# A change to a kernel

A Trainium2 kernel in raw Bass. Each change is traced through the code before it is run; then its result is given, and at the end why.

## The inputs

The reference program's inputs, by name, type and shape:

~~~text
x: float32 [8, 256, 256]
ctx_1024: float32 [8, 256, 256]
g_xattn: float32 [1]
g_ffn: float32 [1]
L0_xattn_Wq: float32 [256, 256]
L0_xattn_Wk: float32 [256, 256]
L0_xattn_Wv: float32 [256, 256]
L0_ffn_Wg: float32 [8, 256]
L0_ffn_W1: float32 [8, 512, 256]
L0_ffn_b1: float32 [8, 512]
L0_ffn_A1: float32 [8, 16, 256]
L0_ffn_B1: float32 [8, 512, 16]
L0_ffn_W2: float32 [8, 256, 512]
L0_ffn_b2: float32 [8, 256]
L0_ffn_A2: float32 [8, 16, 512]
L0_ffn_B2: float32 [8, 256, 16]
L0_ffn_W3: float32 [8, 512, 256]
L0_ffn_b3: float32 [8, 512]
L0_ffn_A3: float32 [8, 16, 256]
L0_ffn_B3: float32 [8, 512, 16]
~~~

## The kernel

This version passes the check below. Parts that the changes do not touch are left out, as marked.

~~~python
from contextlib import ExitStack
import numpy as np
import concourse.bass as bass
from concourse import mybir
F32 = mybir.dt.float32
F32R = mybir.dt.float32r
BF16 = mybir.dt.bfloat16
I32 = mybir.dt.int32
U32 = mybir.dt.uint32
ALU = mybir.AluOpType
ACT = mybir.ActivationFunctionType
AX = mybir.AxisListType.X
P = 128
B, S, D = 8, 256, 256
E, HID, R, K = 8, 512, 16, 2
TOK = B * S
NJ = TOK // P
CH = D // P
HC = HID // P
TPB = S // P
NT_SLOTS = TOK * K // P + E - 1
XBUF = 4
KJ = K * NJ
EPS = 1e-5
GAMMA = 0.96875
KINDS = 3
WCOL = CH * HID
# ... lines 28 to 34 stand in the diff
C_TILE = C_HI + KJ
C_E = C_TILE + NT_SLOTS
C_P = C_E + E
C_PAD = C_P + 1
C_END = C_PAD + 1
# ... lines 40 to 45 stand in the diff
        def sb(stack, name, shape, dt=F32):
            return stack.enter_context(nc.sbuf_tensor(name, shape, dt))
        def sem(name):
            return whole.enter_context(nc.semaphore(name))
        bank = [whole.enter_context(nc.psum_tensor(f"bank{i}", [P, 512], F32)) for i in range(8)]
        WH = sb(whole, "WH", [P, E * KINDS * WCOL], F32R)
        WL = sb(whole, "WL", [P, E * KINDS * WCOL], BF16)
        ident = sb(whole, "ident", [P, P])
        cst = sb(whole, "cst", [P, C_END])
        tg = sb(whole, "tg", [P, 2])
        M2 = sb(whole, "M2", [P, NJ, K])
# ... lines 57 to 67 stand in the diff
        xn = sb(early, "xn", [P, TPB, D])
        xnT = sb(early, "xnT", [P, CH, S])
        xn2 = [sb(early, f"xn2_{p}", [P, TPB, D]) for p in range(2)]
        xn2T = sb(early, "xn2T", [P, CH, S])
        qT = sb(early, "qT", [P, 2, S])
        kT = sb(early, "kT", [P, 2, S])
        v = [sb(early, f"v{p}", [P, TPB, D]) for p in range(2)]
# ... lines 75 to 101 stand in the diff
        CNT = sb(route, "CNT", [P, E, NJ]); INC = sb(route, "INC", [P, E, NJ])
        ti = sb(route, "ti", [P, E], I32); ts = sb(route, "ts", [P, E], I32)
        nt = sb(route, "nt", [P, E]); tend = sb(route, "tend", [P, E]); base = sb(route, "base", [P, E])
        one8 = sb(route, "one8", [P, E])
        Z = sb(route, "Z", [P, E, NJ]); PO = sb(route, "PO", [P, E, NJ])
        PK = sb(route, "PK", [P, K, E, NJ]); pos = sb(route, "pos", [P, K, NJ])
        posi = sb(route, "posi", [P, KJ], I32); sli = sb(route, "sli", [P, KJ], I32)
        tli = sb(route, "tli", [P, KJ], I32)
        slf = sb(route, "slf", [P, KJ]); tlf = sb(route, "tlf", [P, KJ])
# ... lines 111 to 122 left out
        xh = [sb(tiles, f"xh{p}", [P, D], F32R) for p in range(2)]
        xl = [sb(tiles, f"xl{p}", [P, D], F32R) for p in range(2)]
        xb = [sb(tiles, f"xb{p}", [P, D], BF16) for p in range(2)]
        sl = sb(tiles, "sl", [P, HID]); g = sb(tiles, "g", [P, HID])
        gh = sb(tiles, "gh", [P, HID], F32R); gl = sb(tiles, "gl", [P, HID], F32R)
        gb = sb(tiles, "gb", [P, HID], BF16)
        ys = [sb(tiles, f"ys{p}", [P, D]) for p in range(2)]
        yk = [[sb(tiles, f"yk{p}{k}", [P, TPB, D]) for k in range(K)] for p in range(2)]
        tiles.close()
# ... lines 132 to 148 stand in the diff
        s_top, s_two = sem("s_top"), sem("s_two")
        s_r = sem("s_r")
        s_braw, s_bzero, s_b = sem("s_braw"), sem("s_bzero"), sem("s_b")
        s_H, s_rank, s_at, s_slots = sem("s_H"), sem("s_rank"), sem("s_at"), sem("s_slots")
        s_routed, s_e2, s_dl = sem("s_routed"), sem("s_e2"), sem("s_dl")
        s_X2 = sem("s_X2")
        s_gi, s_si = sem("s_gi"), sem("s_si")
        s_xg = [sem(f"s_xg{q}") for q in range(XBUF)]
        s_xT, s_xh, s_xl, s_xb = sem("s_xT"), sem("s_xh"), sem("s_xl"), sem("s_xb")
        s_h1, s_h3, s_silu, s_g = sem("s_h1"), sem("s_h3"), sem("s_silu"), sem("s_g")
        s_gT, s_gh, s_gl, s_gb = sem("s_gT"), sem("s_gh"), sem("s_gl"), sem("s_gb")
        s_y, s_ys = sem("s_y"), sem("s_ys")
        s_scat = [sem(f"s_scat{p}") for p in range(2)]
        s_yk = [sem(f"s_yk{p}") for p in range(2)]
# ... lines 163 to 169 stand in the diff
            with engine.Fori(1, B // 2) as r:
                for u in range(2):
                    step(2 * r + u, u, True, True, True)
            step(B, 0, False, True, True)
            step(B + 1, 1, False, False, True)
        def tile_steps(engine, step):
            turns = (NT_SLOTS - XBUF - (XBUF - 1)) // XBUF
            for i in range(XBUF):
                step(i, i, i == 0, True)
            with engine.Fori(1, turns + 1) as r:
                for q in range(XBUF):
                    step(XBUF * r + q, q, False, True)
            for i in range(XBUF * (turns + 1), NT_SLOTS):
                step(i, i % XBUF, False, i + 1 < NT_SLOTS)
        def half(s, u):
            return (s - u) // 2
        def pos_wait(eng, sm, val):
            if not isinstance(val, int) or val > 0:
# ... lines 188 to 234 stand in the diff
            for slot in range(3):
                sp.dma_start(braw[32 * slot:32 * slot + E, :], biases).then_inc(s_braw, 16)
            sp.dma_start(X2[:], x2_d.rearrange("(j p) d -> p j d", p=P)).then_inc(s_X2, 16)
            sp.wait_ge(s_scat[0], 16 * ((NT_SLOTS + 1) // 2))
            sp.wait_ge(s_scat[1], 16 * (NT_SLOTS // 2))
            def load(b, p):
                for k in range(K):
                    sp.dma_start(yk[p][k][:], y_d[bass.ds(k * TOK + b * S, S), :].rearrange("(t p) d -> p t d", p=P)
                                 ).then_inc(s_yk[p], 16)
            def store(b):
                sp.wait_ge(s_fin, b + 1)
                settle(sp)
                sp.dma_start(out[b].rearrange("(t p) d -> p t d", p=P), X2[:, bass.ds(b * TPB, TPB), :]).then_inc(s_outd, 16)
            load(0, 0)
            load(1, 1)
            with sp.Fori(0, B // 2 - 1) as r:
                for p in range(2):
                    store(2 * r + p)
                    load(2 * r + p + 2, p)
            store(B - 2)
            store(B - 1)
            sp.wait_ge(s_outd, 16 * B)
# ... lines 257 to 274 stand in the diff
                for t in range(TPB):
                    for c in range(CH):
                        last = nc.tensor.transpose(pT[:, c * S + t * P:c * S + (t + 1) * P], src[:, t, c * P:(c + 1) * P],
# ... lines 278 to 283 stand in the diff
                    for m in range(2):
                        for c in range(CH):
# ... lines 286 to 291 stand in the diff
                    for kb in range(TPB):
                        o, n = kb * S, S - kb * P
                        for m in range(2):
                            last = nc.tensor.matmul(pS[:, o:o + n], kT[:, m, kb * P:(kb + 1) * P], qT[:, m, kb * P:S],
# ... lines 296 to 309 stand in the diff
                    pe.wait_ge(s_v, s)
                    pos_wait(pe, s_x2, s - 1)
                    nc.tensor.matmul(pO[:, 0:D], ret[:, 0:P], vv[:, 0, :], start=True, stop=True)
                    nc.tensor.matmul(pO[:, D:2 * D], ret[:, P:2 * P], vv[:, 0, :], start=True, stop=False)
# ... lines 314 to 345 stand in the diff
            nc.tensor.matmul(pK[:, 0:P], tri[:], Hf, start=True, stop=True)
            nc.tensor.matmul(pQ[:, 0:P], ones[:], Hf, start=True, stop=True).then_inc(s_rank, 1)
            for kj in range(KJ):
                if kj % (KJ // 4) == 0:
                    pe.wait_ge(s_at, kj // (KJ // 4) + 1)
                last = nc.tensor.matmul(pV[:, 0:3 * NT_SLOTS], BS[:, kj, :], AT[:, kj].rearrange("p a i -> p (a i)"),
# ... lines 352 to 363 left out
            def up(dst, i, p, e, kind, sig):
                if kind == 0:
                    pos_wait(pe, s_silu, i)
# ... lines 367 to 375 left out
                last.then_inc(sig, 1)
# ... lines 377 to 381 left out
            def down(i, e):
                pos_wait(pe, s_ys, i)
# ... lines 384 to 394 left out
            def tile(i, q, first, more):
# ... lines 396 to 403 left out
                if not first:
                    down(i - 1, expert(i - 1))
            pe.wait_ge(s_routed, 1)
            pe.wait_ge(s_b, 1)
            x_transposes(0, 0)
            tile_steps(pe, tile)
            g_transposes(NT_SLOTS - 1)
# ... lines 411 to 453 stand in the diff
            pX, pH1, pG = bank[0], bank[1], bank[3]
            def x_parts(i, p):
                act.wait_ge(s_xT, i + 1)
                pos_wait(act, s_h3, i - 1)
                nc.scalar.activation(xh[p][:], pX[:, 0:D], ACT.Copy).then_inc(s_xh, 1)
                nc.scalar.activation(xb[p][:], pX[:, 0:D], ACT.Copy).then_inc(s_xb, 1)
            def g_parts(i):
                act.wait_ge(s_gT, i + 1)
                pos_wait(act, s_y, i)
                nc.scalar.activation(gh[:], pG[:, :], ACT.Copy).then_inc(s_gh, 1)
                act.wait_ge(s_gh, i + 1)
                nc.scalar.activation(gb[:], gh[:].bitcast(F32), ACT.Copy).then_inc(s_gb, 1)
            def tile(i, q, first, more):
# ... lines 467 to 469 left out
                if not first:
                    g_parts(i - 1)
                act.wait_ge(s_h1, i + 1)
                pos_wait(act, s_g, i)
                nc.scalar.activation(sl[:], pH1[:, :], ACT.Silu).then_inc(s_silu, 1)
            act.wait_ge(s_routed, 1)
            x_parts(0, 0)
            tile_steps(act, tile)
# ... lines 478 to 521 stand in the diff
            for slot in range(3):
                part = SEL[32 * slot:32 * slot + E, :, :]
                nc.gpsimd.affine_select(out=part, in_=part, compare_op=ALU.not_equal, fill=1.0, base=0,
                                        pattern=[[-1, E], [0, P]], channel_multiplier=1).then_inc(s_bzero, 1)
            pool.wait_ge(s_bzero, 5)
            pool.wait_ge(s_braw, 48)
            nc.gpsimd.tensor_copy(bhi[:], braw[:]).then_inc(s_bzero, 1)
            nc.gpsimd.tensor_copy(B3[:], braw[:]).then_inc(s_bzero, 1)
            pool.wait_ge(s_bzero, 7)
            nc.gpsimd.tensor_tensor(braw[:], braw[:], bhi[:], ALU.subtract).then_inc(s_bzero, 1)
            pool.wait_ge(s_bzero, 8)
            nc.gpsimd.tensor_copy(bmid[:], braw[:]).then_inc(s_bzero, 1)
            pool.wait_ge(s_bzero, 9)
            nc.gpsimd.tensor_copy(B3[32:64, :], braw[32:64, :]).then_inc(s_bzero, 1)
            pool.wait_ge(s_bzero, 10)
            nc.gpsimd.tensor_tensor(B3[64:96, :], braw[64:96, :], bmid[64:96, :], ALU.subtract).then_inc(s_b, 1)
            pool.wait_ge(s_b, 1)
            def gather(i, q):
                pos_wait(pool, s_xT, i - XBUF + 1)
# ... lines 541 to 543 left out
                nc.gpsimd.tensor_copy(gi[p][:], gidx[:, bass.ds(i, 1)]).then_inc(s_gi, 1)
# ... lines 545 to 549 left out
            def scatter(i, p):
                if not isinstance(i, int) or i >= 2:
                    pool.wait_ge(s_scat[p], 16 * half(i, p))
                nc.gpsimd.tensor_copy(si[p][:], sidx[:, bass.ds(i, 1)]).then_inc(s_si, 1)
# ... lines 554 to 562 left out
            def tile(i, q, first, more):
                if not isinstance(i, int) or i + XBUF - 1 < NT_SLOTS:
                    gather(i + (XBUF - 1), (q + XBUF - 1) % XBUF)
                if not first:
                    scatter(i - 1, (q + 1) % 2)
            tile_steps(pool, tile)
# ... lines 569 to 582 stand in the diff
                    last = nc.vector.tensor_tensor(dst[:], bankt[:, :].rearrange("p (m t) -> p m t", m=2), t, ALU.mult)
                last.then_inc(sig, 1)
            def stats(src, st, mv, sig, n):
                for t in range(TPB):
                    last = nc.vector.bn_stats(st[:, t, :], src[:, t, :])
                last.then_inc(s_ln, 1)
                dve.wait_ge(s_ln, n + 1)
                settle(dve)
# ... lines 591 to 646 stand in the diff
                    nc.vector.tensor_copy(L8[:], pL[:, 0:TPB * E].rearrange("p (t e) -> p t e", t=TPB)).then_inc(s_L, 1)
                    dve.wait_ge(s_L, b + 1)
                    settle(dve)
                    for t in range(TPB):
# ... lines 651 to 653 left out
                    settle(dve)
                    for t in range(TPB):
                        last = nc.vector.max_index(I8[:, t, :], M8[:, t, :], L8[:, t, :])
                    last.then_inc(s_top, 1)
                    dve.wait_ge(s_top, 2 * b + 2)
# ... lines 659 to 665 stand in the diff
                done[0] += 1
                ins.then_inc(s_r, 1)
                dve.wait_ge(s_r, done[0])
# ... lines 669 to 675 stand in the diff
            nc.vector.memset(one8[:], 1.0)
            then(nc.vector.tensor_copy(idxf[:], I2[:].rearrange("p j k -> p k j")))
            for k in range(K):
                last = nc.vector.tensor_tensor(OH[:, k], col(C_E, E).unsqueeze(2).to_broadcast([P, E, NJ]),
                                               idxf[:, k].unsqueeze(1).to_broadcast([P, E, NJ]), ALU.is_equal)
            then(last)
            nc.vector.tensor_tensor(H[:], OH[:, 0], OH[:, 1], ALU.add).then_inc(s_H, 1)
# ... lines 683 to 731 left out
            nc.vector.scalar_tensor_tensor(sidx[:], nh[:], col(C_PAD, 1), val[:], ALU.mult, ALU.add).then_inc(s_routed, 1)
            pX, pH3, pG, pY = bank[0], bank[2], bank[3], bank[4]
            def x_rest(i, p):
                dve.wait_ge(s_xh, i + 1)
                dve.wait_ge(s_xb, i + 1)
                nc.vector.tensor_tensor(xl[p][:], pX[:, 0:D], xh[p][:].bitcast(F32), ALU.subtract).then_inc(s_xl, 1)
            def g_rest(i):
                dve.wait_ge(s_gh, i + 1)
                nc.vector.tensor_tensor(gl[:], pG[:, :], gh[:].bitcast(F32), ALU.subtract).then_inc(s_gl, 1)
            def product(i):
                dve.wait_ge(s_silu, i + 1)
                dve.wait_ge(s_h3, i + 1)
                nc.vector.tensor_tensor(g[:], pH3[:, :], sl[:], ALU.mult).then_inc(s_g, 1)
            def result(i, p):
                dve.wait_ge(s_y, i + 1)
                if not isinstance(i, int) or i >= 2:
                    dve.wait_ge(s_scat[p], 16 * half(i, p))
                nc.vector.tensor_copy(ys[p][:], pY[:, 0:D]).then_inc(s_ys, 1)
# ... lines 750 to 775 left out
def shape_tables():
    f = np.float32
    base = (np.arange(0, D, 2, dtype=f) + f(0.4 * D)) / f(1.4 * D)
    at = np.arange(S, dtype=f)
    scale = np.power(base[None, :], (at[:, None] / f(512.0))).astype(f)
    freqs = (f(1.0) / np.power(f(10000.0), np.arange(D // 2, dtype=f) / f(D // 2))).astype(f)
    angle = (at[:, None] * freqs[None, :]).astype(f)
    sin, cos = np.sin(angle).astype(f), np.cos(angle).astype(f)
    inv = f(1.0) / scale
    tabs = np.stack([cos * scale, sin * scale, cos * inv, sin * inv], 0)
# ... lines 786 to 792 stand in the diff
    c[:, C_TRI:C_TRI + P] = p[:, None] < p[None, :]
    c[:, C_IOTA:C_IOTA + P] = p[None, :]
    c[:, C_SEG:C_SEG + P] = (p % NJ != 0)[None, :]
    c[:, C_HI:C_HI + KJ] = np.arange(KJ)[None, :]
    c[:, C_TILE:C_TILE + NT_SLOTS] = np.arange(NT_SLOTS)[None, :]
    c[:, C_E:C_E + E] = np.arange(E)[None, :]
# ... lines 799 to 801 left out
def kernel(**inputs):
    import concourse.bacc as bacc
    from concourse.bass_utils import run_bass_kernel_spmd
    a = {k: np.asarray(v) for k, v in inputs.items()}
    order = np.concatenate([np.arange(0, D, 2), np.arange(1, D, 2)])
    chunks = lambda w: w.reshape(-1, P, w.shape[-1]).transpose(1, 0, 2).reshape(P, -1)
    qkv = np.stack([chunks(a["L0_xattn_Wq"].T[:, order]), chunks(a["L0_xattn_Wk"].T[:, order]),
                    chunks(a["L0_xattn_Wv"].T)], 1)
# ... lines 810 to 817 stand in the diff
        "ctxT": a["ctx_1024"].transpose(0, 2, 1).reshape(B, CH, P, S).transpose(0, 2, 1, 3),
        "wqkv": qkv.reshape(P, 3, CH, D),
        "tables": tabs,
        "mask": mask,
        "gates_in": np.broadcast_to(np.concatenate([a["g_xattn"], a["g_ffn"]])[None, :], (P, 2)),
        "w_all": w_all,
        "lora": lora,
        "biases": np.concatenate([f("b1"), f("b3"), f("b2")], 1),
# ... lines 826 to 836 left out
~~~

## The check

Each version is built for the chip and then run in the instruction-level simulator with its race detector on. The run must end, and the outputs must be finite and agree with the reference within bounds. A version can fail by a data race, a semaphore race, a deadlock, NaN or inf, wrong values, a read of memory that it has not written, or a refusal by the build. The simulator fills memory that was never written with NaN and refuses most reads of bytes that still belong to an earlier tile.

## Change 1, to the kernel above

~~~diff
--- before.py
+++ after.py
@@ -28,7 +28,9 @@
 UNITS = 2 * KINDS
 UC = WCOL // 2
 LCOL = D + HID
-LROWS = 3 * 32
+LROWS = 3 * R
+NSTAGE = 4
+BROWS = 3 * 32
 BCOL = 2 * HID + D
 C_TRI, C_IOTA, C_SEG = 0, P, 2 * P
 C_HI = 3 * P
@@ -40,6 +42,7 @@
 def flamingo(nc, x, ctxT, wqkv, tables, mask, gates_in, w_all, lora, biases, wgT, ident_in, consts, out):
     xn2_d = nc.dram_tensor("xn2_rows", (TOK, D), F32, kind="Internal").ap()
     x2_d = nc.dram_tensor("x2_rows", (TOK, D), F32, kind="Internal").ap()
+    lora_d = nc.dram_tensor("lora_parts", (3, E * R, KINDS * LCOL), F32, kind="Internal").ap()
     y_d = nc.dram_tensor("y_rows", (K * TOK, D), F32, kind="Internal").ap()
     whole = ExitStack()
     with whole:
@@ -57,11 +60,10 @@
         I2 = sb(whole, "I2", [P, NJ, K])
         early = ExitStack()
         tab = sb(early, "tab", [P, 4, S])
-        msk = sb(early, "msk", [P, 3 * P])
+        msk = sb(early, "msk", [P, 2 * P])
         wq = sb(early, "wq", [P, 3, CH, D])
         wg = sb(early, "wg", [P, CH, E])
         gin = sb(early, "gin", [P, 2])
-        eps_t = sb(early, "eps_t", [P, 1])
         xs = [sb(early, f"xs{p}", [P, TPB, D]) for p in range(2)]
         x2 = [sb(early, f"x2_{p}", [P, TPB, D]) for p in range(2)]
         cx = [sb(early, f"cx{p}", [P, CH, S]) for p in range(2)]
@@ -75,27 +77,28 @@
         ret = sb(early, "ret", [P, 3 * P])
         tA = sb(early, "tA", [P, 2, S])
         tB = sb(early, "tB", [P, 2, S])
-        stage = [sb(early, f"stage{i}", [P, UC]) for i in range(3)]
-        LR = sb(early, "LR", [LROWS, LCOL])
-        LS = sb(early, "LS", [LROWS, LCOL], F32R)
+        stage = [sb(early, f"stage{i}", [P, UC]) for i in range(NSTAGE)]
+        LS = [sb(early, f"LS{i}", [LROWS, LCOL], F32R) for i in range(2)]
         st1 = sb(early, "st1", [P, TPB, 6]); mv1 = sb(early, "mv1", [P, TPB, 2])
-        sd1 = sb(early, "sd1", [P, TPB]); rs1 = sb(early, "rs1", [P, TPB])
+        eps_t = sb(early, "eps_t", [P, 1])
+        sd1 = sb(early, "sd1", [P, TPB]); sd2 = sb(early, "sd2", [P, TPB])
+        rs1 = sb(early, "rs1", [P, TPB]); nm1 = sb(early, "nm1", [P, TPB])
         st2 = sb(early, "st2", [P, TPB, 6]); mv2 = sb(early, "mv2", [P, TPB, 2])
-        sd2 = sb(early, "sd2", [P, TPB]); rs2 = sb(early, "rs2", [P, TPB])
+        rs2 = sb(early, "rs2", [P, TPB]); nm2 = sb(early, "nm2", [P, TPB])
         L8 = sb(early, "L8", [P, TPB, E])
         M8 = sb(early, "M8", [P, TPB, 8])
         I8 = sb(early, "I8", [P, TPB, 8], U32)
         early.close()
-        SEL = sb(whole, "SEL", [LROWS, E, P], BF16)
-        B3 = sb(whole, "B3", [LROWS, BCOL], BF16)
+        SEL = sb(whole, "SEL", [BROWS, E, P], BF16)
+        B3 = sb(whole, "B3", [BROWS, BCOL], BF16)
         X2 = sb(whole, "X2", [P, NJ, D])
         gate = sb(whole, "gate", [P, K, NJ])
         gidx = sb(whole, "gidx", [P, NT_SLOTS], U32)
         sidx = sb(whole, "sidx", [P, NT_SLOTS], U32)
         eid = sb(whole, "eid", [1, NT_SLOTS], I32)
         route = ExitStack()
-        braw = sb(route, "braw", [LROWS, BCOL]); bmid = sb(route, "bmid", [LROWS, BCOL], BF16)
-        bhi = sb(route, "bhi", [LROWS, BCOL], BF16)
+        braw = sb(route, "braw", [BROWS, BCOL]); bmid = sb(route, "bmid", [BROWS, BCOL], BF16)
+        bhi = sb(route, "bhi", [BROWS, BCOL], BF16)
         tri = sb(route, "tri", [P, P], BF16); ones = sb(route, "ones", [P, P], BF16)
         idxf = sb(route, "idxf", [P, K, NJ])
         OH = sb(route, "OH", [P, K, E, NJ], BF16); H = sb(route, "H", [P, E, NJ], BF16)
@@ -132,17 +135,17 @@
         s_waited = sem("s_waited")
         s_tab, s_gin, s_cst = sem("s_tab"), sem("s_gin"), sem("s_cst")
         s_xload, s_ctx = [sem(f"s_xload{p}") for p in range(2)], [sem(f"s_ctx{p}") for p in range(2)]
-        s_stage = [sem(f"s_stage{i}") for i in range(3)]
-        s_lraw, s_lzero = sem("s_lraw"), sem("s_lzero")
-        s_store = sem("s_store")
+        s_stage = [sem(f"s_stage{i}") for i in range(NSTAGE)]
+        s_lraw, s_lhi, s_lpart, s_lstore = sem("s_lraw"), sem("s_lhi"), sem("s_lpart"), sem("s_lstore")
+        s_ls = [sem(f"s_ls{i}") for i in range(2)]
+        s_store = [sem(f"s_store{p}") for p in range(2)]
         s_eps, s_tg = sem("s_eps"), sem("s_tg")
-        s_lhi, s_lfix = sem("s_lhi"), sem("s_lfix")
         s_unit, s_add, s_wh, s_wl = sem("s_unit"), sem("s_add"), sem("s_wh"), sem("s_wl")
         s_kproj, s_vproj, s_qproj = sem("s_kproj"), sem("s_vproj"), sem("s_qproj")
         s_krot, s_qrot, s_kT, s_qT, s_v = sem("s_krot"), sem("s_qrot"), sem("s_kT"), sem("s_qT"), sem("s_v")
         s_scores, s_ret, s_out, s_x2 = sem("s_scores"), sem("s_ret"), sem("s_out"), sem("s_x2")
-        s_mv1, s_sd1, s_xn, s_xnTp, s_xnT = sem("s_mv1"), sem("s_sd1"), sem("s_xn"), sem("s_xnTp"), sem("s_xnT")
-        s_mv2, s_sd2, s_xn2, s_xn2Tp, s_xn2T = (sem("s_mv2"), sem("s_sd2"), sem("s_xn2"), sem("s_xn2Tp"),
+        s_mv1, s_sd1, s_nm1, s_xn, s_xnTp, s_xnT = sem("s_mv1"), sem("s_sd1"), sem("s_nm1"), sem("s_xn"), sem("s_xnTp"), sem("s_xnT")
+        s_mv2, s_sd2, s_nm2, s_xn2, s_xn2Tp, s_xn2T = (sem("s_mv2"), sem("s_sd2"), sem("s_nm2"), sem("s_xn2"), sem("s_xn2Tp"),
                                                  sem("s_xn2T"))
         s_logit, s_L = sem("s_logit"), sem("s_L")
         s_ln = sem("s_ln")
@@ -163,7 +166,9 @@
         s_sum, s_fin = sem("s_sum"), sem("s_fin")
         s_outd = sem("s_outd")
         block = whole.enter_context(nc.Block())
-        pK, pQ, pV, pT, pS, pO, pW, pL = bank
+        pK, pQ, pV, pT, pS, pO = bank[:6]
+        pW = bank[6:8]
+        pL = pS[:, 3 * P:3 * P + TPB * E]
         def batch_steps(engine, step):
             for s in (0, 1):
                 step(s, s % 2, True, s >= 1, False)
@@ -188,47 +193,82 @@
                 eng.wait_ge(sm, val)
         def settle(eng):
             eng.sem_inc(s_waited, 1)
+        lspace = lambda e: WH[:, e * KINDS * WCOL:e * KINDS * WCOL + KINDS * LCOL]
+        lraw = lspace(E - 1).bitcast(F32)
+        lpart = [lspace(E - 2 - i) for i in range(3)]
+        lA = [(k * LCOL, k * LCOL + (D if k < 2 else HID)) for k in range(KINDS)]
+        lB = [(lA[k][1], (k + 1) * LCOL) for k in range(KINDS)]
         w_dst = lambda t, e, m: t[:, bass.ds((e * UNITS + m) * UC, UC)]
         @block.sync
         def _(sp):
+            sp.sem_inc(s_store[0], 32)
+            sp.sem_inc(s_store[1], 32)
+            def load_x(t, u):
+                pos_wait(sp, s_x2, t - 1)
+                settle(sp)
+                if not isinstance(t, int) or t >= 2:
+                    sp.wait_ge(s_store[1 - u], 32 * ((t + u) // 2))
+                    settle(sp)
+                sp.dma_start(xs[u][:], x[t]).then_inc(s_xload[u], 16)
+            def load_ctx(t, u):
+                pos_wait(sp, s_vproj, t - 1)
+                settle(sp)
+                sp.dma_start(cx[u][:], ctxT[t]).then_inc(s_ctx[u], 16)
+            def load_units(s, u, kind):
+                i = s * KINDS + kind
+                lb = (u * KINDS + kind) % 2
+                pos_wait(sp, s_unit, 2 * i - 2)
+                if isinstance(i, int) and i == 0:
+                    sp.wait_ge(s_lstore, 48)
+                settle(sp)
+                for slot in range(3):
+                    sp.dma_start(LS[lb][slot * R:(slot + 1) * R, :].bitcast(F32),
+                                 lora_d[slot, bass.ds(s * R, R), kind * LCOL:(kind + 1) * LCOL]).then_inc(s_ls[lb], 16)
+                for m in (2 * kind, 2 * kind + 1):
+                    pos_wait(sp, s_wl, s * UNITS + m - NSTAGE + 1)
+                    settle(sp)
+                    b = (u * UNITS + m) % NSTAGE
+                    sp.dma_start(stage[b][:], w_all[s, m]).then_inc(s_stage[b], 16)
+            sp.dma_start(gin[:], gates_in).then_inc(s_gin, 16)
+            load_x(0, 0)
+            sp.dma_start(cx[0][:], ctxT[0]).then_inc(s_ctx[0], 16)
             sp.dma_start(wq[:], wqkv).then_inc(s_tab, 16)
+            sp.dma_start(ident[:], ident_in).then_inc(s_tab, 16)
             sp.dma_start(tab[:], tables).then_inc(s_tab, 16)
             sp.dma_start(msk[:], mask).then_inc(s_tab, 16)
             sp.dma_start(wg[:], wgT).then_inc(s_tab, 16)
-            sp.dma_start(ident[:], ident_in).then_inc(s_tab, 16)
-            sp.dma_start(gin[:], gates_in).then_inc(s_gin, 16)
+            def turn(t, u):
+                more = not isinstance(t, int) or t < B
+                units = not isinstance(t, int) or t <= B
+                done = not isinstance(t, int) or t >= 2
+                q = u
+                if more:
+                    load_ctx(t, u)
+                if units:
+                    load_units(t - 1, 1 - u, 0)
+                if more:
+                    load_x(t, u)
+                if done:
+                    rows = bass.ds((t - 2) * S, S)
+                    sp.wait_ge(s_x2, t - 1)
+                    settle(sp)
+                    sp.dma_start(x2_d[rows, :].rearrange("(t p) d -> p t d", p=P), x2[q][:]).then_inc(s_store[q], 16)
+                if units:
+                    load_units(t - 1, 1 - u, 1)
+                    load_units(t - 1, 1 - u, 2)
+                if done:
+                    sp.wait_ge(s_xn2, t - 1)
+                    settle(sp)
+                    sp.dma_start(xn2_d[rows, :].rearrange("(t p) d -> p t d", p=P), xn2[q][:]).then_inc(s_store[q], 16)
+            turn(1, 1)
+            with sp.Fori(1, B // 2) as r:
+                for u in range(2):
+                    turn(2 * r + u, u)
+            turn(B, 0)
+            turn(B + 1, 1)
             sp.dma_start(cst[:], consts).then_inc(s_cst, 16)
-            sp.wait_ge(s_lzero, 1)
-            def step(s, u, one, two, three):
-                if one:
-                    pos_wait(sp, s_vproj, s - 1)
-                    settle(sp)
-                    sp.dma_start(cx[u][:], ctxT[s]).then_inc(s_ctx[u], 16)
-                    pos_wait(sp, s_x2, s - 1)
-                    settle(sp)
-                    sp.dma_start(xs[u][:], x[s]).then_inc(s_xload[u], 16)
-                    for m in range(UNITS):
-                        n = s * UNITS + m
-                        if m % 2 == 0:
-                            i = s * KINDS + m // 2
-                            pos_wait(sp, s_lfix, 2 * i)
-                            settle(sp)
-                            for slot in range(3):
-                                sp.dma_start(LR[32 * slot:32 * slot + R, :], lora[s, m // 2]).then_inc(s_lraw, 16)
-                        pos_wait(sp, s_wl, n - 2)
-                        settle(sp)
-                        sp.dma_start(stage[m % 3][:], w_all[s, m]).then_inc(s_stage[m % 3], 16)
-                if three:
-                    b = s - 2
-                    sp.wait_ge(s_x2, b + 1)
-                    settle(sp)
-                    sp.dma_start(x2_d[bass.ds(b * S, S), :].rearrange("(t p) d -> p t d", p=P), x2[u][:]).then_inc(s_store, 16)
-                    sp.wait_ge(s_xn2, b + 1)
-                    settle(sp)
-                    sp.dma_start(xn2_d[bass.ds(b * S, S), :].rearrange("(t p) d -> p t d", p=P), xn2[u][:]).then_inc(s_store, 16)
-                    sp.wait_ge(s_store, 32 * (b + 1))
-                    settle(sp)
-            batch_steps(sp, step)
+            for q in range(2):
+                sp.wait_ge(s_store[q], 32 * (B // 2 + 1))
             sp.wait_ge(s_wl, E * UNITS)
             sp.wait_ge(s_L, B)
             sp.wait_ge(s_bzero, 1)
@@ -257,18 +297,20 @@
         @block.tensor
         def _(pe):
             pe.wait_ge(s_tab, 5 * 16)
-            def unit(s, m):
+            def unit(s, u, m):
                 kind, n = m // 2, s * UNITS + m
+                i, lb = s * KINDS + kind, (u * KINDS + kind) % 2
                 if m % 2 == 0:
-                    pe.wait_ge(s_lfix, 2 * (s * KINDS + kind + 1))
-                pos_wait(pe, s_add, n)
+                    pe.wait_ge(s_ls[lb], 48 * ((i - lb) // 2 + 1))
+                pos_wait(pe, s_add, n - 1)
+                L = LS[lb]
                 if kind < 2:
                     c = m % 2
-                    last = nc.tensor.matmul(pW[:, :], LS[:, c * P:(c + 1) * P], LS[:, D:LCOL], start=True, stop=True)
+                    last = nc.tensor.matmul(pW[m % 2][:, :], L[:, c * P:(c + 1) * P], L[:, D:LCOL], start=True, stop=True)
                 else:
-                    for i in range(2):
-                        c = 2 * (m % 2) + i
-                        last = nc.tensor.matmul(pW[:, i * D:(i + 1) * D], LS[:, c * P:(c + 1) * P], LS[:, HID:LCOL],
+                    for h in range(2):
+                        c = 2 * (m % 2) + h
+                        last = nc.tensor.matmul(pW[m % 2][:, h * D:(h + 1) * D], L[:, c * P:(c + 1) * P], L[:, HID:LCOL],
                                                 start=True, stop=True)
                 last.then_inc(s_unit, 1)
             def transposes(src, sig):
@@ -278,6 +320,10 @@
                                                    ident[:])
                 last.then_inc(sig, 1)
             def step(s, u, one, two, three):
+                def units(*ms):
+                    for m in ms:
+                        unit(s, u, m)
+                late = isinstance(s, int) and s == 0
                 if one:
                     pe.wait_ge(s_ctx[u], 16 * (half(s, u) + 1))
                     pos_wait(pe, s_krot, s)
@@ -286,6 +332,9 @@
                             last = nc.tensor.matmul(pK[:, m * S:(m + 1) * S], wq[:, 1, c, m * P:(m + 1) * P], cx[u][:, c, :],
                                                     start=(c == 0), stop=(c == CH - 1))
                     last.then_inc(s_kproj, 1)
+                if three:
+                    pe.wait_ge(s_xn2, s - 1)
+                    transposes(xn2[u], s_xn2Tp)
                 if two:
                     pe.wait_ge(s_kT, 2 * s)
                     pe.wait_ge(s_qT, 2 * s)
@@ -296,14 +345,12 @@
                                                     start=(m == 0), stop=(m == 1))
                     last.then_inc(s_scores, 1)
                 if one:
-                    unit(s, 0)
-                    pos_wait(pe, s_v, s)
-                    for t in range(TPB):
-                        for c in range(CH):
-                            last = nc.tensor.matmul(pV[:, t * D:(t + 1) * D], cx[u][:, c, t * P:(t + 1) * P], wq[:, 2, c, :],
-                                                    start=(c == 0), stop=(c == CH - 1))
-                    last.then_inc(s_vproj, 1)
-                    unit(s, 1)
+                    if not late:
+                        units(0, 1)
+                    if three:
+                        pe.wait_ge(s_xn2T, s - 1)
+                    pe.wait_ge(s_xn, s + 1)
+                    transposes(xn, s_xnTp)
                 if two:
                     vv = v[1 - u]
                     pe.wait_ge(s_ret, s)
@@ -314,32 +361,32 @@
                     nc.tensor.matmul(pO[:, D:2 * D], ret[:, 2 * P:3 * P], vv[:, 1, :], start=False, stop=True
                                      ).then_inc(s_out, 1)
                 if one:
-                    pe.wait_ge(s_xn, s + 1)
-                    transposes(xn, s_xnTp)
-                    unit(s, 2)
+                    if not late:
+                        units(2)
+                    pos_wait(pe, s_v, s)
+                    for t in range(TPB):
+                        for c in range(CH):
+                            last = nc.tensor.matmul(pV[:, t * D:(t + 1) * D], cx[u][:, c, t * P:(t + 1) * P], wq[:, 2, c, :],
+                                                    start=(c == 0), stop=(c == CH - 1))
+                    last.then_inc(s_vproj, 1)
+                if three:
+                    pe.wait_ge(s_xn2T, s - 1)
+                    for t in range(TPB):
+                        for c in range(CH):
+                            last = nc.tensor.matmul(pL[:, t * E:(t + 1) * E], xn2T[:, c, t * P:(t + 1) * P], wg[:, c, :],
+                                                    start=(c == 0), stop=(c == CH - 1))
+                    last.then_inc(s_logit, 1)
+                if one:
+                    if not late:
+                        units(3)
                     pe.wait_ge(s_xnT, s + 1)
-                if three:
-                    pe.wait_ge(s_xn2, s - 1)
-                    transposes(xn2[u], s_xn2Tp)
-                if one:
-                    unit(s, 3)
+                    pos_wait(pe, s_qrot, s)
                     for m in range(2):
                         for c in range(CH):
                             last = nc.tensor.matmul(pQ[:, m * S:(m + 1) * S], wq[:, 0, c, m * P:(m + 1) * P], xnT[:, c, :],
                                                     start=(c == 0), stop=(c == CH - 1))
                     last.then_inc(s_qproj, 1)
-                    unit(s, 4)
-                if three:
-                    pe.wait_ge(s_xn2T, s - 1)
-                    if not one:
-                        pe.wait_ge(s_L, s - 2)
-                    for t in range(TPB):
-                        for c in range(CH):
-                            last = nc.tensor.matmul(pL[:, t * E:(t + 1) * E], xn2T[:, c, t * P:(t + 1) * P], wg[:, c, :],
-                                                    start=(c == 0), stop=(c == CH - 1))
-                    last.then_inc(s_logit, 1)
-                if one:
-                    unit(s, 5)
+                    units(*((0, 1, 2, 3) if late else ()), 4, 5)
             batch_steps(pe, step)
             Hf = H[:].rearrange("p e j -> p (e j)")
             pe.wait_ge(s_H, 1)
@@ -411,43 +458,60 @@
             down(NT_SLOTS - 1, expert(NT_SLOTS - 1))
         @block.scalar
         def _(act):
+            act.dma_start(lraw, lora).then_inc(s_lraw, 16)
+            act.wait_ge(s_eps, 1)
             act.wait_ge(s_gin, 16)
             nc.scalar.activation(tg[:], gin[:], ACT.Tanh).then_inc(s_tg, 1)
-            act.wait_ge(s_eps, 1)
-            def lora_hi(s, kind):
-                i = s * KINDS + kind
-                act.wait_ge(s_lraw, 48 * (i + 1))
-                pos_wait(act, s_unit, 2 * i)
-                nc.scalar.activation(LS[:, :], LR[:, :], ACT.Copy).then_inc(s_lhi, 1)
-            def weight_hi(s, m):
+            def rounded_factors():
+                act.wait_ge(s_lraw, 16)
+                nc.scalar.activation(lpart[0], lraw, ACT.Copy).then_inc(s_lhi, 1)
+                for part, cols in ((1, lB), (2, lA)):
+                    for a, b in cols:
+                        last = nc.scalar.activation(lpart[part][:, a:b], lraw[:, a:b], ACT.Copy)
+                    last.then_inc(s_lpart, 1)
+                act.wait_ge(s_lpart, 2 + 2 * KINDS)
+                for part in range(3):
+                    act.dma_start(lora_d[part], lpart[part].bitcast(F32)).then_inc(s_lstore, 16)
+            def weight_hi(s, u, m):
                 act.wait_ge(s_add, s * UNITS + m + 1)
-                nc.scalar.activation(w_dst(WH, s, m), stage[m % 3][:], ACT.Copy).then_inc(s_wh, 1)
+                nc.scalar.activation(w_dst(WH, s, m), stage[(u * UNITS + m) % NSTAGE][:], ACT.Copy).then_inc(s_wh, 1)
+            def normal(src, rs, nm, dst, sig):
+                for t in range(TPB):
+                    last = nc.scalar.activation(dst[:, t, :], src[:, t, :], ACT.Identity, scale=rs[:, t:t + 1],
+                                                bias=nm[:, t:t + 1])
+                last.then_inc(sig, 1)
             def step(s, u, one, two, three):
                 if one:
-                    lora_hi(s, 0)
                     act.wait_ge(s_mv1, s + 1)
                     nc.scalar.activation(sd1[:], mv1[:, :, 1], ACT.Sqrt, bias=eps_t[:]).then_inc(s_sd1, 1)
-                    act.wait_ge(s_vproj, s + 1)
-                    pos_wait(act, s_out, s - 1)
-                    nc.scalar.activation(v[u][:].rearrange("p t d -> p (t d)"), pV[:, :], ACT.Copy).then_inc(s_v, 1)
-                    weight_hi(s, 0)
-                    weight_hi(s, 1)
-                    lora_hi(s, 1)
-                    act.wait_ge(s_xnTp, s + 1)
-                    pos_wait(act, s_qproj, s)
-                    nc.scalar.activation(xnT[:].rearrange("p c t -> p (c t)"), pT[:, :], ACT.Copy).then_inc(s_xnT, 1)
-                if two:
-                    act.wait_ge(s_mv2, s)
-                    nc.scalar.activation(sd2[:], mv2[:, :, 1], ACT.Sqrt, bias=eps_t[:]).then_inc(s_sd2, 1)
+                    act.wait_ge(s_nm1, s + 1)
+                    pos_wait(act, s_xnTp, s)
+                    normal(xs[u], rs1, nm1, xn, s_xn)
+                if isinstance(s, int) and s == 0:
+                    rounded_factors()
                 if three:
                     act.wait_ge(s_xn2Tp, s - 1)
                     nc.scalar.activation(xn2T[:].rearrange("p c t -> p (c t)"), pT[:, :], ACT.Copy).then_inc(s_xn2T, 1)
-                if one:
-                    weight_hi(s, 2)
-                    weight_hi(s, 3)
-                    lora_hi(s, 2)
-                    weight_hi(s, 4)
-                    weight_hi(s, 5)
+                late = isinstance(s, int) and s == 0
+                if one:
+                    if not late:
+                        weight_hi(s, u, 0)
+                        weight_hi(s, u, 1)
+                    act.wait_ge(s_xnTp, s + 1)
+                    nc.scalar.activation(xnT[:].rearrange("p c t -> p (c t)"), pT[:, :], ACT.Copy).then_inc(s_xnT, 1)
+                    act.wait_ge(s_vproj, s + 1)
+                    nc.scalar.activation(v[u][:].rearrange("p t d -> p (t d)"), pV[:, :], ACT.Copy).then_inc(s_v, 1)
+                if two:
+                    q = 1 - u
+                    if not one:
+                        act.wait_ge(s_store[q], 32 * (B // 2))
+                    act.wait_ge(s_mv2, s)
+                    nc.scalar.activation(sd2[:], mv2[:, :, 1], ACT.Sqrt, bias=eps_t[:]).then_inc(s_sd2, 1)
+                    act.wait_ge(s_nm2, s)
+                    normal(x2[q], rs2, nm2, xn2[q], s_xn2)
+                if one:
+                    for m in range(0 if late else 2, UNITS):
+                        weight_hi(s, u, m)
             batch_steps(act, step)
             act.wait_ge(s_dl, 1)
             nc.scalar.activation(e2[:], dl[:], ACT.Exp).then_inc(s_e2, 1)
@@ -478,44 +542,36 @@
             g_parts(NT_SLOTS - 1)
         @block.gpsimd
         def _(pool):
-            nc.gpsimd.memset(LR[:, :], 0.0).then_inc(s_lzero, 1)
-            nc.gpsimd.memset(eps_t[:], EPS).then_inc(s_eps, 1)
-            def lora_lo(s, kind):
-                i = s * KINDS + kind
-                a = D if kind < 2 else HID
-                pool.wait_ge(s_lhi, i + 1)
-                pos_wait(pool, s_wl, s * UNITS + 2 * kind)
-                for n, (rows, c0, c1) in enumerate(((32, 0, a), (64, a, LCOL))):
-                    part = (slice(rows, rows + R), slice(c0, c1))
-                    nc.gpsimd.tensor_tensor(LS[part], LR[part], LS[part].bitcast(F32), ALU.subtract).then_inc(s_lfix, 1)
-                    pool.wait_ge(s_lfix, 2 * i + n + 1)
-            def weight_lo(s, m):
+            def weight_lo(s, u, m):
                 pool.wait_ge(s_wh, s * UNITS + m + 1)
-                nc.gpsimd.tensor_tensor(w_dst(WL, s, m), stage[m % 3][:], w_dst(WH, s, m).bitcast(F32),
+                nc.gpsimd.tensor_tensor(w_dst(WL, s, m), stage[(u * UNITS + m) % NSTAGE][:], w_dst(WH, s, m).bitcast(F32),
                                         ALU.subtract).then_inc(s_wl, 1)
             def rotated(dst, sig):
                 nc.gpsimd.tensor_tensor(dst[:, 0, :], tA[:, 0, :], tB[:, 1, :], ALU.subtract).then_inc(sig, 1)
                 nc.gpsimd.tensor_tensor(dst[:, 1, :], tA[:, 1, :], tB[:, 0, :], ALU.add).then_inc(sig, 1)
+            nc.gpsimd.memset(eps_t[:], EPS).then_inc(s_eps, 1)
+            pool.wait_ge(s_lhi, 1)
+            for a, b in lB:
+                nc.gpsimd.tensor_tensor(lpart[2][:, a:b], lraw[:, a:b], lpart[0][:, a:b].bitcast(F32), ALU.subtract
+                                        ).then_inc(s_lpart, 1)
             def step(s, u, one, two, three):
                 if one:
-                    lora_lo(s, 0)
                     pool.wait_ge(s_krot, s + 1)
                     if two:
                         pool.wait_ge(s_scores, s)
                     rotated(kT, s_kT)
-                    weight_lo(s, 0)
-                    weight_lo(s, 1)
-                    lora_lo(s, 1)
-                    weight_lo(s, 2)
-                    weight_lo(s, 3)
-                    lora_lo(s, 2)
+                    late = isinstance(s, int) and s == 0
+                    if not late:
+                        for m in range(4):
+                            weight_lo(s, u, m)
                     pool.wait_ge(s_qrot, s + 1)
                     rotated(qT, s_qT)
-                    weight_lo(s, 4)
-                    weight_lo(s, 5)
+                    for m in range(0 if late else 4, UNITS):
+                        weight_lo(s, u, m)
             batch_steps(pool, step)
             pool.wait_ge(s_L, B)
-            pool.wait_ge(s_store, 32 * B)
+            for q in range(2):
+                pool.wait_ge(s_store[q], 32 * (B // 2 + 1))
             nc.gpsimd.memset(braw[:, :], 0.0).then_inc(s_bzero, 1)
             nc.gpsimd.memset(SEL[:], 0.0).then_inc(s_bzero, 1)
             pool.wait_ge(s_bzero, 2)
@@ -569,14 +625,11 @@
             scatter(NT_SLOTS - 1, (NT_SLOTS - 1) % 2)
         @block.vector
         def _(dve):
-            dve.wait_ge(s_tab, 5 * 16)
-            dve.wait_ge(s_tg, 1)
-            dve.wait_ge(s_cst, 16)
-            def add(s, m):
-                n = s * UNITS + m
+            def add(s, u, m):
+                n, b = s * UNITS + m, (u * UNITS + m) % NSTAGE
                 dve.wait_ge(s_unit, n + 1)
-                dve.wait_ge(s_stage[m % 3], 16 * (2 * s + m // 3 + 1))
-                nc.vector.tensor_tensor(stage[m % 3][:], pW[:, :], stage[m % 3][:], ALU.add).then_inc(s_add, 1)
+                dve.wait_ge(s_stage[b], 16 * ((n - b) // NSTAGE + 1))
+                nc.vector.tensor_tensor(stage[b][:], pW[m % 2][:, :], stage[b][:], ALU.add).then_inc(s_add, 1)
             def rotate(bankt, which, sig):
                 for dst, row in ((tA, 0), (tB, 1)):
                     t = tab[:, which + row, :].unsqueeze(1).to_broadcast([P, 2, S])
@@ -591,56 +644,58 @@
                 for t in range(TPB):
                     last = nc.vector.bn_aggr(mv[:, t, :], st[:, t, :])
                 last.then_inc(sig, 1)
-            def normal(src, mv, sd, rs, dst, sig, n):
+            def scales(mv, sd, rs, nm, sig, n):
                 nc.vector.reciprocal(rs[:], sd[:]).then_inc(s_ln, 1)
                 dve.wait_ge(s_ln, n + 1)
-                for t in range(TPB):
-                    last = nc.vector.tensor_scalar(dst[:, t, :], src[:, t, :], mv[:, t, 0:1], rs[:, t:t + 1],
-                                                   ALU.subtract, ALU.mult)
-                last.then_inc(sig, 1)
+                nc.vector.scalar_tensor_tensor(nm[:], mv[:, :, 0], -1.0, rs[:], ALU.mult, ALU.mult).then_inc(sig, 1)
+            dve.wait_ge(s_xload[0], 16)
+            stats(xs[0], st1, mv1, s_mv1, 0)
+            dve.wait_ge(s_sd1, 1)
+            scales(mv1, sd1, rs1, nm1, s_nm1, 1)
+            dve.wait_ge(s_lhi, 1)
+            for a, b in lA:
+                nc.vector.tensor_tensor(lpart[1][:, a:b], lraw[:, a:b], lpart[0][:, a:b].bitcast(F32), ALU.subtract
+                                        ).then_inc(s_lpart, 1)
+            dve.wait_ge(s_tab, 5 * 16)
+            dve.wait_ge(s_tg, 1)
             def step(s, u, one, two, three):
-                ln = 4 * s - 2 if not isinstance(s, int) else (0 if s == 0 else 4 * s - 2)
-                if not one:
-                    ln = 4 * B - 2
-                if one:
+                first = isinstance(s, int) and s == 0
+                ln = 4 * s - 2
+                if one:
+                    if not first:
+                        dve.wait_ge(s_xload[u], 16 * (half(s, u) + 1))
+                        dve.wait_ge(s_xn, s)
+                        stats(xs[u], st1, mv1, s_mv1, ln)
+                        dve.wait_ge(s_sd1, s + 1)
+                        scales(mv1, sd1, rs1, nm1, s_nm1, ln + 1)
+                        ln = ln + 2
                     dve.wait_ge(s_kproj, s + 1)
                     pos_wait(dve, s_qT, 2 * s)
                     rotate(pK, 2, s_krot)
                 if two:
                     dve.wait_ge(s_scores, s)
                     pos_wait(dve, s_out, s - 1)
-                    nc.vector.tensor_tensor(ret[:], pS[:, 0:3 * P], msk[:], ALU.mult).then_inc(s_ret, 1)
-                if one:
-                    dve.wait_ge(s_xload[u], 16 * (half(s, u) + 1))
-                    stats(xs[u], st1, mv1, s_mv1, ln)
-                    add(s, 0)
-                    dve.wait_ge(s_sd1, s + 1)
-                    pos_wait(dve, s_xnTp, s)
-                    normal(xs[u], mv1, sd1, rs1, xn, s_xn, ln + 1)
-                    add(s, 1)
-                    ln = ln + 2
+                    nc.vector.tensor_tensor(ret[:, 0:2 * P], pS[:, 0:2 * P], msk[:], ALU.mult)
+                    nc.vector.tensor_tensor(ret[:, 2 * P:3 * P], pS[:, 2 * P:3 * P], msk[:, 0:P], ALU.mult).then_inc(s_ret, 1)
+                if one and not first:
+                    add(s, u, 0)
+                    add(s, u, 1)
                 if two:
                     q = 1 - u
                     if not one:
-                        dve.wait_ge(s_store, 32 * (s - 2))
+                        dve.wait_ge(s_store[q], 32 * (B // 2))
                     dve.wait_ge(s_out, s)
                     nc.vector.scalar_tensor_tensor(x2[q][:].rearrange("p t d -> p (t d)"), pO[:, :], tg[:, 0:1],
                                                    xs[q][:].rearrange("p t d -> p (t d)"), ALU.mult, ALU.add
                                                    ).then_inc(s_x2, 1)
                     dve.wait_ge(s_x2, s)
+                    pos_wait(dve, s_xn2, s - 1)
                     stats(x2[q], st2, mv2, s_mv2, ln)
-                    if one:
-                        add(s, 2)
+                if one and not first:
+                    add(s, u, 2)
+                if two:
                     dve.wait_ge(s_sd2, s)
-                    normal(x2[q], mv2, sd2, rs2, xn2[q], s_xn2, ln + 1)
-                elif one:
-                    add(s, 2)
-                if one:
-                    add(s, 3)
-                    dve.wait_ge(s_qproj, s + 1)
-                    dve.wait_ge(s_kT, 2 * (s + 1))
-                    rotate(pQ, 0, s_qrot)
-                    add(s, 4)
+                    scales(mv2, sd2, rs2, nm2, s_nm2, ln + 1)
                 if three:
                     b = s - 2
                     dve.wait_ge(s_logit, b + 1)
@@ -659,7 +714,13 @@
                     nc.vector.tensor_copy(M2[:, bass.ds(b * TPB, TPB), :], M8[:, :, 0:K]).then_inc(s_two, 1)
                     nc.vector.tensor_copy(I2[:, bass.ds(b * TPB, TPB), :], I8[:, :, 0:K]).then_inc(s_two, 1)
                 if one:
-                    add(s, 5)
+                    if not first:
+                        add(s, u, 3)
+                    dve.wait_ge(s_qproj, s + 1)
+                    dve.wait_ge(s_kT, 2 * (s + 1))
+                    rotate(pQ, 0, s_qrot)
+                    for m in range(0 if first else 4, UNITS):
+                        add(s, u, m)
             batch_steps(dve, step)
             done = [0]
             def then(ins):
@@ -669,7 +730,9 @@
             col = lambda c, n: cst[:, c:c + n]
             dve.wait_ge(s_two, 2 * B)
             dve.wait_ge(s_wl, E * UNITS)
-            dve.wait_ge(s_store, 32 * B)
+            for q in range(2):
+                dve.wait_ge(s_store[q], 32 * (B // 2 + 1))
+            dve.wait_ge(s_cst, 16)
             nc.vector.tensor_tensor(dl[:], M2[:, :, 1], M2[:, :, 0], ALU.subtract).then_inc(s_dl, 1)
             nc.vector.tensor_copy(tri[:], col(C_TRI, P))
             nc.vector.memset(ones[:], 1.0)
@@ -786,7 +849,7 @@
     tabs = np.ascontiguousarray(tabs.transpose(2, 0, 1)).astype(f)
     u, v = np.arange(S, dtype=f)[None, :], np.arange(P, dtype=f)[:, None]
     first = np.where(u >= v, np.power(f(GAMMA), np.maximum(u - v, 0)), 0).astype(f)
-    return tabs, np.ascontiguousarray(np.concatenate([first, first[:, 0:P]], 1))
+    return tabs, first
 def routing_constants():
     c = np.zeros((P, C_END), np.float32)
     p = np.arange(P)
@@ -810,8 +873,8 @@
     f = lambda n: a["L0_ffn_" + n]
     w_all = np.stack([np.stack([chunks(f("W1")[e].T), chunks(f("W3")[e].T), chunks(f("W2")[e].T)]) for e in range(E)])
     w_all = w_all.reshape(E, KINDS, P, 2, UC).transpose(0, 1, 3, 2, 4).reshape(E, UNITS, P, UC)
-    lora = np.stack([np.stack([np.concatenate([f("A1")[e], f("B1")[e].T], 1), np.concatenate([f("A3")[e], f("B3")[e].T], 1),
-                               np.concatenate([f("A2")[e], f("B2")[e].T], 1)]) for e in range(E)])
+    lora = np.concatenate([np.concatenate([f("A1")[e], f("B1")[e].T, f("A3")[e], f("B3")[e].T, f("A2")[e], f("B2")[e].T], 1)
+                           for e in range(E)])
     tabs, mask = shape_tables()
     arrays = {
         "x": a["x"].reshape(B, TPB, P, D).transpose(0, 2, 1, 3),
~~~

### Trace

1. Hunks in order.
- Constants: `LROWS` becomes 48, `NSTAGE = 4`, `BROWS = 96`.
- `lora_d` is a new DRAM scratch.
- `msk` shrinks. `LR` goes, `LS` becomes two buffers, `stage` four. `nm1`, `nm2` are added and `eps_t` moves. `SEL`, `B3`, `braw`, `bmid`, `bhi` use `BROWS`.
- Semaphores: `s_store` is split in two. `s_ls`, `s_lpart`, `s_lstore`, `s_nm1`, `s_nm2` are new.
- PSUM: `pW = bank[6:8]`, and `pL` moves into bank 4 as `pS[:, 384:400]`.
- SP: new `turn`, `load_x`, `load_ctx`, `load_units`.
- PE: alternating `pW`, reordered step, and the block `if not one: pe.wait_ge(s_L, s - 2)` is removed.
- ScalarE: the factor load and rounding, and `normal`. GpSimd: residuals, fewer tasks. VectorE: `scales`, split mask, reordered adds.
- Host: the mask and `lora` layouts.

2. Space, in bytes per partition.
- Whole: WH 98304, WL 49152, ident 512, cst 465*4=1860, tg 8, M2 128, I2 128, giving 150092.
- Early large: tab 4096, msk 1024, wq 6144, wg 64, gin 8, xs 4096, x2 4096, cx 4096, xn 2048, xnT 2048, xn2 4096, xn2T 2048, qT and kT 4096, v 4096, ret 1536, tA and tB 4096, stage 8192, LS 6144, giving 62024.
- Small: 180 for the statistics and `eps_t`, plus 192 for L8, M8, I8.
- Total: 212488. The Trainium skill's SBUF page leaves about 208 KiB. The margin is about 340, and even 32-byte padding (about 312) fits.

3. Are the factor parts complete before the store to `lora_d`? `lraw` sits in expert 7's WH space and parts 0..2 in experts 6, 5, 4. Each is 2304 columns of 3072. ScalarE writes part 0 and increments `s_lhi`. ScalarE then gives two `s_lpart`, VectorE three and GpSimd three, so `act.wait_ge(s_lpart, 2 + 2 * KINDS)` at 8 needs all of them. VectorE and GpSimd waited on `s_lhi`, so part 0 is ordered too. Parts are (A hi, B hi), (A lo, B hi), (A hi, B lo), so the 48-row contraction gives the right three products. WH for expert 4 is written only after units that follow `sp.wait_ge(s_lstore, 48)`.

4. `s_ls` counts: i=0 has lb=0 and needs 48; i=1 has lb=1 and needs 48; i=2 has lb=0 and needs 96. For s=1, u=1, i=3 has lb=(3+0)%2=1 and needs 48*2. Before loading i, SP waits `s_unit >= 2i-2`, meaning unit group i-2, the previous user of that buffer, is done. The count cannot mix loads.

5. Stage ring: b=(u*6+m)%4. n=6 (u=1, m=0) gives 2, equal to 6%4; n=12 gives 0. Expected count 16*((n-b)//4+1) is 32 for n=6. Reload waits `s_wl >= n-3`, the last reader of that slot.

6. Does step 0 hang? SP's m=4 load of expert 0 needs `s_wl >= 1`. GpSimd performs those only after `qT`, which needs `s_qrot >= 1`. PE issues qproj before the late units, and VectorE rotates before the adds. cx[0] and xs[0] are already loaded. Turn 2 calls `load_x(2)`, which waits `s_x2 >= 1`. VectorE's step 1 needs adds 0 and 1 first, loaded by `load_units(1, .., 0)` ahead of it. The chain moves.

7. `s_store`: both start with 32 added by SP. Turn 3 waits s_store[0] >= 64, meaning batch 0 stored both halves. Turn 7 waits s_store[0] >= 128, which covers batches 0, 2, 4. In turn 8 no `load_x` runs, but VectorE and ScalarE in step 8 wait s_store[1] >= 128 before rewriting x2[1] and xn2[1]. The final count 160 = 32 + 4*32 matches. The skill's DMA page asks for a semaphore at 0 at first DMA use; the pre-increment strays from that, with all later waits at full totals. It stays a small doubt.

8. Bank 4 now holds scores and logits. Who orders PE's writes against VectorE's two readers? Take middle step s=4. PE scores wait `s_qT >= 8`. GpSimd produced that after `s_qrot >= 4`, which VectorE gave at the end of its step 3, after the `L8` copy there. So the step-3 copy is finished before scores. The step-4 logits follow `pe.wait_ge(s_ret, s)`, so the mask reads are finished too. A middle trip is ordered.

9. Step 8 (`step(B, 0, False, True, True)`): scores wait `s_qT >= 16`, given after step 7's copy, so that is ordered. PE then waits `s_ret >= 8`, issues `pO`, and writes logits of batch 6 into bank 4, raising `s_logit` to 7.

10. Step 9 (`step(B + 1, 1, False, False, True)`): PE has no scores and no projection. Its waits are `pe.wait_ge(s_xn2, s - 1)` at 8 and `pe.wait_ge(s_xn2T, s - 1)` at 8, after which it writes logits of batch 7 to `pS[:, 384:400]`. Which VectorE event does this follow? `s_xn2`=8 comes from ScalarE's step 8, which waits `s_mv2 >= 8` and `s_nm2 >= 8`. VectorE's step 8 issues `scales(...)`, raising `s_nm2`, and only afterwards `dve.wait_ge(s_logit, 7)` and `nc.vector.tensor_copy(L8[:], pL[...])` for batch 6.

11. Could another edge cover it? `s_xn2T`=8 comes from ScalarE after `s_xn2Tp`, and ScalarE waits on nothing after `s_nm2` from VectorE. ScalarE's `s_store[1]` wait concerns batch 5's stores. The copy's increment `s_L`=7 is waited on by VectorE itself; SP and GpSimd wait for 8 only later. PE's former `if not one: pe.wait_ge(s_L, s - 2)`, which at s=9 demanded exactly 7, is gone and nothing in the new three-block replaces it.

12. So VectorE's read of batch 6's logits and PE's write of batch 7's, at the same bytes of bank 4, have no order. In time the copy probably runs first, since ScalarE must still normalise, PE transpose and ScalarE copy. That would keep values right, but it is latency rather than a dependency. The PSUM page asks that PSUM be guarded by semaphore per bank and quadrant.

13. Remaining places. `pT`: xn transposes wait `s_xn2T`, and the next xn2 transposes follow PE's `s_xnT` wait. `v[u]`: vproj is issued after the earlier out matmul on PE. `pW[m % 2]`: `s_add >= n-1` covers unit n-2. `pQ`: `pos_wait(pe, s_qrot, s)` is added. The mask split has `first[:, 0:P]` for the third block, same values as before.

14. Weighing: counts, space and progress close. The pair in steps 10 to 12 is unordered on every schedule by its semaphores, and a detector that follows waits should flag it before values are compared. Forecast: a data race on `pL` in the last step, with the pre-incremented `s_store` a lesser doubt.

Verdict before the run: it fails with a data race (chance of passing: 8 in 100).

### Result

The version failed with a data race.

~~~text
PsumBankConflict: PSUM bank conflict (core 0): PE WRITE(bank4) and the earlier DVE READ(bank4) both use PSUM bank 4, partitions 0-31, and nothing orders them: the earlier instruction is DVE instruction #246 and engine PE is only synchronized with DVE instructions through #245.
Prior Instruction I-4017 : DVE TensorCopy wait:S[s_logit]>=7 out=[dt.float32@L8_set:[[16, 128], [1, 16]]] in=[dt.float32@bank4_set+384:[[512, 128], [1, 16]]]  update:S[s_L]++1
Current Instruction I-881 :  PE Matmult wait:S[s_xn2T]>=8 out=[dt.float32@bank4_set+384:[[512, 128], [1, 8]]] in=[dt.float32@wg_set:[[16, 128], [1, 8]], dt.float32@xn2T_set:[[512, 128], [1, 128]]] start_tensor_calc=True stop_tensor_calc=False tile_size=(128, 128) tile_position=(0, 0) 
~~~

## Trying a fix

Steps 10 to 12 found this. PE's I-881 (`s_xn2T` >= 8) is the batch 7 logits write to bank 4; DVE's I-4017, instruction #246, is the batch 6 `L8` copy giving `s_L` = 7, and PE is synchronized only through #245. The deleted `s_L` wait must return.

~~~diff
--- before.py
+++ after.py
@@ -372,4 +372,6 @@
                 if three:
                     pe.wait_ge(s_xn2T, s - 1)
+                    if not one:
+                        pe.wait_ge(s_L, s - 2)
                     for t in range(TPB):
                         for c in range(CH):
~~~

At s=9 PE now waits for `s_L` >= 7, which the batch 6 copy gives; VectorE needs only `s_logit` = 7 from step 8, so no cycle arises. At s=8 the count 6 is already due, and each next increment follows PE's logits. Space is unchanged. A later fault in the overlay or in the left-out expert phase may have been hidden, and the pre-incremented `s_store` is a smaller doubt. Chance of passing: 88 in 100.

The patched version passed the check.

The run confirms that the restored wait closes the reported pair and that no later fault shows in the check; the patched version was not run on a chip. It cures the fault and gives up only the overlap of the last logits with the previous copy. At s = 8 the wait adds nothing that the scores' order lacks. "The deleted `s_L` wait must return" is too strong: the same wait before PE's last `xn2` transposes would also order the pair.

## Why change 1 failed

The deciding rule is the PSUM page's in the Trainium skill: guard PSUM by bank and quadrant, since a TensorE write and a VectorE read there at once raise `PSUM_COLLISION`, and the reader mostly gets wrong data. Before the change, the `if not one` wait protected the last step. A chip has the same missing order and would be harmed if the copy ran late; how often that would happen is not run.

The trace in hindsight. The forecast was right, and by the real cause. Steps 10 and 11 decided it, and they hold. The recounts hold too: 212488 bytes, eight `s_lpart` increments, `s_store` at 64, 128 and 160.

The patched version keeps the pre-incremented `s_store`, so that doubt did not fail the check. Against the DMA page's rule that the semaphore be 0 at first DMA use, its effect on a chip is not run.

To carry over. When a reordering drops a PE wait that sits under `if not one`, walk the drain steps separately. The work under `if one`, whose waits also order PSUM reuse in middle steps, runs in neither of them, and the scores do not run in the last, so find which wait still covers the last read of the bank.
